# RoPE-sum step of the next batch's Q/K split moved from GpSimd to VectorE, with a new projection schedule and later score maxima

A Trainium2 kernel in raw Bass, reviewed for correctness before it was run.

## The reference

~~~python
import numpy as np
import jax
import jax.numpy as jnp
def _softmax(x, axis=-1):
    return jax.nn.softmax(x, axis=axis)
def _gelu(x):
    return jax.nn.gelu(x, approximate=True)
def _silu(x):
    return jax.nn.silu(x)
def _sigmoid(x):
    return jax.nn.sigmoid(x)
def _layernorm(x, axis=-1, eps=1e-05):
    m = jnp.mean(x, axis=axis, keepdims=True)
    v = jnp.var(x, axis=axis, keepdims=True)
    return (x - m) / jnp.sqrt(v + eps)
def _scatter_add(tgt, idx, src, axis=0):
    return tgt.at[idx].add(src)
def _segment_sum(src, seg, n):
    return jax.ops.segment_sum(src, seg, n)
kernel_name = 'mk_seq_postln_d1_jaxref_r8_39df27'
def setup_inputs(seed: int=0):
    np.random.seed(seed)
    _w = jnp.asarray
    def _L0_attn_setup():
        import jax, jax.numpy as jnp
        import numpy as np
        D_MODEL = 128
        NUM_HEADS = 16
        D_K = D_MODEL // NUM_HEADS
        ROPE_THETA = 10000.0
        def _apply_rope(t):
            S, dk = (t.shape[-2], t.shape[-1])
            inv_freq = 1.0 / ROPE_THETA ** (jnp.arange(0, dk, 2) / dk)
            angles = jnp.outer(jnp.arange(S), inv_freq)
            cos = jnp.repeat(jnp.cos(angles), 2, axis=-1).astype(t.dtype)
            sin = jnp.repeat(jnp.sin(angles), 2, axis=-1).astype(t.dtype)
            t_even = t[..., 0::2]
            t_odd = t[..., 1::2]
            t_rot = jnp.stack([-t_odd, t_even], axis=-1).reshape(t.shape)
            return t * cos + t_rot * sin
        key = jax.random.key(seed)
        kx, kq, kk, kv, ko = jax.random.split(key, 5)
        B, S = (4, 256)
        std = (2.0 / (D_MODEL + D_MODEL)) ** 0.5
        def w(k):
            return jax.random.truncated_normal(k, -3.0, 3.0, (D_MODEL, D_MODEL), jnp.float32) * std
        return {'x': jax.random.normal(kx, (B, S, D_MODEL), jnp.float32), 'Wq': w(kq), 'Wk': w(kk), 'Wv': w(kv), 'Wo': w(ko)}
    _L0_attn_in = _L0_attn_setup()
    def _L0_ffn_setup():
        import jax, jax.numpy as jnp
        import numpy as np
        B, S, H, E, F = (2, 256, 128, 8, 512)
        key = jax.random.key(seed)
        k1, k2, k3, k4 = jax.random.split(key, 4)
        h = jax.random.normal(k1, (B, S, H), dtype=jnp.float32)
        Wr = jax.random.normal(k2, (H, E), dtype=jnp.float32) / np.sqrt(H)
        W1 = jax.random.normal(k3, (E, H, F), dtype=jnp.float32) / np.sqrt(H)
        W2 = jax.random.normal(k4, (E, F, H), dtype=jnp.float32) / np.sqrt(F)
        return {'h': h, 'Wr': Wr, 'W1': W1, 'W2': W2}
    _L0_ffn_in = _L0_ffn_setup()
    _d = {'L0_attn_x': _L0_attn_in['x'], 'L0_attn_Wq': _L0_attn_in['Wq'], 'L0_attn_Wk': _L0_attn_in['Wk'], 'L0_attn_Wv': _L0_attn_in['Wv'], 'L0_attn_Wo': _L0_attn_in['Wo'], 'L0_ffn_Wr': _L0_ffn_in['Wr'], 'L0_ffn_W1': _L0_ffn_in['W1'], 'L0_ffn_W2': _L0_ffn_in['W2']}
    _x0 = _d['L0_attn_x']
    _d['L0_attn_x'] = jax.random.normal(jax.random.fold_in(jax.random.key(seed), 1), (4, 1024, 128), dtype=_x0.dtype)
    del _x0
    return _d
def reference(L0_attn_x, L0_attn_Wq, L0_attn_Wk, L0_attn_Wv, L0_attn_Wo, L0_ffn_Wr, L0_ffn_W1, L0_ffn_W2):
    def _L0_attn_ref(x, Wq, Wk, Wv, Wo):
        import jax, jax.numpy as jnp
        import numpy as np
        D_MODEL = 128
        NUM_HEADS = 16
        D_K = D_MODEL // NUM_HEADS
        ROPE_THETA = 10000.0
        def _apply_rope(t):
            S, dk = (t.shape[-2], t.shape[-1])
            inv_freq = 1.0 / ROPE_THETA ** (jnp.arange(0, dk, 2) / dk)
            angles = jnp.outer(jnp.arange(S), inv_freq)
            cos = jnp.repeat(jnp.cos(angles), 2, axis=-1).astype(t.dtype)
            sin = jnp.repeat(jnp.sin(angles), 2, axis=-1).astype(t.dtype)
            t_even = t[..., 0::2]
            t_odd = t[..., 1::2]
            t_rot = jnp.stack([-t_odd, t_even], axis=-1).reshape(t.shape)
            return t * cos + t_rot * sin
        B, S, D = x.shape
        H, dk = (NUM_HEADS, D_K)
        q = jnp.einsum('bsi,io->bso', x, Wq).reshape(B, S, H, dk).swapaxes(1, 2)
        k = jnp.einsum('bsi,io->bso', x, Wk).reshape(B, S, H, dk).swapaxes(1, 2)
        v = jnp.einsum('bsi,io->bso', x, Wv).reshape(B, S, H, dk).swapaxes(1, 2)
        q = _apply_rope(q)
        k = _apply_rope(k)
        scores = jnp.einsum('bhqd,bhkd->bhqk', q, k) / dk ** 0.5
        causal = jnp.tril(jnp.ones((S, S), dtype=bool))
        scores = jnp.where(causal, scores, -jnp.inf)
        attn = jax.nn.softmax(scores, axis=-1)
        out = jnp.einsum('bhqk,bhkd->bhqd', attn, v)
        out = out.swapaxes(1, 2).reshape(B, S, D)
        return jnp.einsum('bsi,io->bso', out, Wo)
    def _L0_ffn_ref(h, Wr, W1, W2):
        import jax, jax.numpy as jnp
        import numpy as np
        B, S, H, E, F = (2, 256, 128, 8, 512)
        g = jax.nn.softmax(h @ Wr, axis=-1)
        top2_w, top2_idx = jax.lax.top_k(g, 2)
        top2_w = top2_w / jnp.sum(top2_w, axis=-1, keepdims=True)
        hid = jax.nn.relu(jnp.einsum('bsh,ehf->bsef', h, W1))
        expert_out = jnp.einsum('bsef,efh->bseh', hid, W2)
        top2_out = jnp.take_along_axis(expert_out, top2_idx[..., None], axis=2)
        return jnp.sum(top2_out * top2_w[..., None], axis=2)
    x = L0_attn_x
    x = _layernorm(x + _L0_attn_ref(x, L0_attn_Wq, L0_attn_Wk, L0_attn_Wv, L0_attn_Wo), axis=-1)
    x = _layernorm(x + _L0_ffn_ref(x, L0_ffn_Wr, L0_ffn_W1, L0_ffn_W2), axis=-1)
    return x
_drawn_inputs = setup_inputs
def setup_inputs(seed=0):
    import zlib
    import numpy as np
    out = dict(_drawn_inputs(seed))
    spreads = {}
    factors = {}
    for name, (base, spread) in spreads.items():
        noise = np.random.default_rng([zlib.crc32(name.encode()), seed]).standard_normal(out[name].shape)
        drawn = base * np.exp(spread * noise) if base else spread * noise
        out[name] = jnp.asarray(drawn.astype(out[name].dtype))
    for name, factor in factors.items():
        out[name] = (out[name] * factor).astype(out[name].dtype)
    return out
~~~

## The kernel before

This version passed the check below.

Parts that the change does not touch are left out, as marked.

~~~python
from contextlib import ExitStack
import numpy as np
import concourse.bass as bass
from concourse import mybir
F32 = mybir.dt.float32
BF16 = mybir.dt.bfloat16
U32 = mybir.dt.uint32
ALU = mybir.AluOpType
ACT = mybir.ActivationFunctionType
AX = mybir.AxisListType
P = 128
D = 128
H = 16
DK = D // H
G = 4
NG = H // G
NEG = -3.0e38
EPS = 1e-5
SHIFT_AT = 96
SLOTS = 3
RING = 4
def score_items():
    out = []
    for half in range(2):
        for j in range(4 * half + 4):
            w = 512 - max(0, P * j - 512 * half)
            out += [(half, j, (0, 1, 2, 3))] if w <= 256 else [(half, j, (0, 1)), (half, j, (2, 3))]
    return out
def max_items():
    out = []
    for i in range(8):
        if i < 2:
            out.append((0, i, (0, 1, 2, 3)))
        elif i < 4:
            out += [(0, i, (0, 1)), (0, i, (2, 3))]
        else:
            out += [(1, i, (h,)) for h in range(G)]
    return out
E_ITEMS = score_items()
M_ITEMS = max_items()
NE, NM = len(E_ITEMS), len(M_ITEMS)
M_HALF = sum(1 for m in M_ITEMS if m[0] == 0)
E_HALF = sum(1 for e in E_ITEMS if e[0] == 0)
DIAGONAL = [j >= 4 * half for half, j, _ in E_ITEMS]
PV_GROUPS = sorted({(half, j) for half, j, _ in E_ITEMS})
PV_LAST = [max(n for n, e in enumerate(E_ITEMS) if e[:2] == g) for g in PV_GROUPS]
GROUP_OF = [PV_GROUPS.index(e[:2]) for e in E_ITEMS]
PV_PARTS = [1 if j == 0 else GROUP_OF.count(n) for n, (_, j) in enumerate(PV_GROUPS)]
NPV = len(PV_GROUPS)
IN_SLOT = ("E", "M", "MT", "N", "P", "AT", "O", "XT", "LG", "CT", "D")
LEAD = 7
M_FIXED = 120
LN_STEPS, CHOICE_STEPS, RANK_STEPS = 6, 24, 16
def maxima_of(db, g):
    items = [("M", db, g, m) for m in range(NM)]
    return items[:M_HALF + 3] + [("MT", db, g, 0)] + items[M_HALF + 3:]
def frame(db, g, maxima, extra, start=0, stop=NE, late=0):
    e_work = [0 if e < start + late else (512 - max(0, P * j - 512 * half)) * len(heads)
              for e, (half, j, heads) in enumerate(E_ITEMS[:stop])]
    m_work = [P * (M_ITEMS[m][1] + 1) * len(M_ITEMS[m][2]) + M_FIXED if kind == "M" else M_FIXED
              for kind, _, _, m in maxima]
    steps, n = [], 0
    for e in range(start, stop):
        share = sum(e_work[start:e + 1]) / sum(e_work[start:])
        while n < len(maxima) and sum(m_work[:n + 1]) <= share * sum(m_work) + 1:
            steps.append(maxima[n])
            n += 1
        steps.append(("E", db, g, e))
        steps += extra.get(e, [])
    return steps
def output_steps(db, g, first):
    before = {} if first else {2: [("C", *unit_before(db, g), 1)], 4: [("N", *unit_before(db, g), 1)]}
    if (db, g) == (1, 1):
        before[NE - 1] = [("MT", 1, 2, 1)]
    if not first and (db, g) != (0, 2):
        before[1] = [("MT", db, g, 1)]
    return {8: [("C", db, g, 0)], 10: [("N", db, g, 0)], **before}
def unit_before(db, g):
    return (db, g - 1) if g else (db - 1, NG - 1)
def merge(*plans):
    out = {}
    for plan in plans:
        for e, steps in plan.items():
            out[e] = out.get(e, []) + steps
    return out
def projection_plan():
    p = lambda *ms: [("P", 1, 0, m) for m in ms]
    split = lambda which, i: [("G", 1, which, i)]
    return {0: p(0), 1: p(1), 2: p(2), 4: split(0, 0), 5: p(3) + split(0, 1), 6: split(0, 2), 7: p(4) + split(0, 3),
            8: split(0, 4) + [("SQ", 1, 0, 0)], 9: split(1, 0), 10: split(1, 1), 11: split(1, 2) + p(5),
            12: split(1, 3), 13: split(1, 4) + [("SQ", 1, 0, 1), ("SK", 1, 0, 0)]}
def ending(db):
    one = lambda kind, m=0: (kind, db, 0, m)
    ln = [one("L", i) for i in range(LN_STEPS)]
    choice = [one("R", i) for i in range(CHOICE_STEPS)]
    rank = [one("K", i) for i in range(RANK_STEPS)]
    scatter = [one("S", t) for t in range(8)]
    frame0 = {5: [one("AT")], 7: [one("O")], 8: ln[0:3], 11: ln[3:5], 13: ln[5:6], 15: [one("XT")], 16: [one("LG")],
              17: choice[0:6], 18: choice[6:12], 19: choice[12:18]}
    frame1 = merge({0: choice[18:24], 2: [one("CT")], 17: [one("F")]},
                   {3 + i: rank[4 * i:4 * i + 4] for i in range(4)}, {7 + t: [scatter[t]] for t in range(8)})
    return frame0, frame1
def laid(*units):
    return [("V", 1, g, 0) for g in units]
def numbered(steps):
    out, n = [], 0
    steps = steps + [("D", 0, 0, i) for i in range(-sum(x[0] in IN_SLOT for x in steps) % SLOTS)]
    for step in steps:
        out.append((*step, n))
        n += step[0] in IN_SLOT
    return out, n
def units_2_3(last):
    if last:
        weights = {5: [("W2", 0, 0, 0)]}
        return frame(0, 2, maxima_of(0, 3), merge(output_steps(0, 2, False), weights)) + frame(0, 3, [], output_steps(0, 3, False))
    return (frame(0, 2, maxima_of(0, 3), merge(output_steps(0, 2, False), projection_plan()))
            + frame(0, 3, maxima_of(1, 0), merge(output_steps(0, 3, False), {
                0: [("SK", 1, 1, 0)], 6: laid(0), 7: laid(1), 8: laid(2), 10: [("SK", 1, 2, 0)]}), late=3))
def units_0_1():
    end0, end1 = ending(0)
    own = {6: [("SK", 1, 3, 0)], 8: laid(3)}
    return (frame(1, 0, maxima_of(1, 1), merge(output_steps(1, 0, False), end0, own))
            + frame(1, 1, maxima_of(1, 2), merge(output_steps(1, 1, False), end1)))
def steps_before():
    steps = [("P", 1, 0, m) for m in range(3)] + [("G", 1, 0, i) for i in range(5)] + [("SQ", 1, 0, 0)]
    steps += [("P", 1, 0, 3), ("P", 1, 0, 4)] + [("G", 1, 1, i) for i in range(5)] + [("SQ", 1, 0, 1)]
    steps += [("SK", 1, g, 0) for g in range(NG)] + [("P", 1, 0, 5)] + laid(*range(NG))
    first, second = maxima_of(1, 0), maxima_of(1, 1)
    extra = output_steps(1, 0, True)
    steps += first[:M_HALF + LEAD]
    steps += frame(1, 0, first[M_HALF + LEAD:], extra, stop=E_HALF)
    steps += second[:3] + [("MT", 1, 0, 1)] + second[3:LEAD]
    steps += frame(1, 0, second[LEAD:], extra, start=E_HALF)
    steps += frame(1, 1, maxima_of(1, 2), output_steps(1, 1, False))
    return numbered(steps)
def steps_of_batch(last):
    if not last:
        return numbered([("X", 1, 0, 0)] + units_2_3(False) + units_0_1())
    one = lambda kind, m=0: (kind, 0, 0, m)
    end = [("C", 0, NG - 1, 1), ("N", 0, NG - 1, 1), one("AT"), one("O")] + [one("L", i) for i in range(LN_STEPS)]
    end += [one("XT"), one("LG")] + [one("R", i) for i in range(CHOICE_STEPS)] + [one("CT")]
    end += [one("K", i) for i in range(RANK_STEPS)] + [one("S", t) for t in range(8)]
    return numbered(units_2_3(True) + end)
def build(nc, x, Wq, Wk, Wv, Wo, Wr, W1, W2, cos, sin, out):
    B, S, _ = x.shape
    E, _, F = W1.shape
    NT = S // P
    FC = F // P
    T = B * NT
    NTILES = 2 * T + E
    REGION = (T + 1) * P
    RT, RT_CNT = CHOICE_STEPS + RANK_STEPS, 17
    DW = D + 2
    SCALE = float(DK) ** -0.5
    assert S == 1024 and D == P and F == 512 and E == 8
    before, n_before = steps_before()
    body, n_body = steps_of_batch(False)
    tail, _ = steps_of_batch(True)
    assert n_before % SLOTS == 0 and n_body % SLOTS == 0
    ctx = ExitStack()
    with ctx:
        def sb(name, shape, dt=F32):
            return ctx.enter_context(nc.sbuf_tensor(name, shape, dt))
        def sem(name):
            return ctx.enter_context(nc.semaphore(name))
        slot = [ctx.enter_context(nc.psum_tensor(f"slot{i}", [P, 2, 512], F32)) for i in range(SLOTS)]
        opsum = [ctx.enter_context(nc.psum_tensor(f"opsum{i}", [P, 512], F32)) for i in range(2)]
# ... lines 168 to 185 left out
        x_rows = nc.dram_tensor("x_rows", ((E + 1) * REGION, DW), F32).ap()
        y_rows = nc.dram_tensor("y_rows", ((NTILES + E) * P, D), F32).ap()
        w2s = sb("w2s", [P, E, FC, D])
        attention = ctx.enter_context(ExitStack())
        def sb(name, shape, dt=F32):
            return attention.enter_context(nc.sbuf_tensor(name, shape, dt))
# ... lines 192 to 227 left out
        q_dram = nc.dram_tensor("q_dram", (B, H, 3, DK, S), BF16).ap()
        k_dram = nc.dram_tensor("k_dram", (B, H, 5, DK, S), BF16).ap()
# ... lines 230 to 239 left out
        vaug_done = sem("vaug_done")
        split_chain = sem("split_chain")
        parts_out = sem("parts_out")
        stack_in = [sem(f"stack_in{g}") for g in range(NG)]
        mparts_done = sem("mparts_done")
# ... lines 245 to 260 left out
        x1_kept = sem("x1_kept")
        x1_free = sem("x1_free")
        run_zero = sem("run_zero")
        x1_done = sem("x1_done")
# ... lines 265 to 275 left out
        N_TABLE = 17 + E
        N_CONSTS = 16 + 2 * NG
        phase = ctx.enter_context(ExitStack())
        block = phase.enter_context(nc.Block())
        def sections(eng, do):
            do(-1, before)
            with eng.Fori(0, B - 1) as b:
                do(b, body)
            do(B - 1, tail)
        def slot_of(b, n):
            if isinstance(b, int) and b < 0:
                return n % SLOTS, n // SLOTS
            return n % SLOTS, n_before // SLOTS + n // SLOTS + b * (n_body // SLOTS)
        def taken(eng, b, steps, kind, db, g, m):
            n = next(x[4] for x in steps if x[:4] == (kind, db, g, m))
            s, used = slot_of(b, n)
# ... lines 292 to 324 left out
        def split_step(eng, ops, bb, which, m):
            if m:
                eng.wait_ge(split_chain, 5 * (2 * bb + which) + m)
            if m == 0:
                ops.tensor_tensor(rope, tcos[:, :], tsin[:, :], ALU.add).then_inc(split_chain, 1)
            elif m == 2:
                ops.tensor_tensor(rest[:, :], rope, parts[:, which, 0, :], ALU.subtract).then_inc(split_chain, 1)
            else:
                ops.tensor_tensor(parts[:, which, 2, :], rest[:, :], parts[:, which, 1, :], ALU.subtract
                                  ).then_inc(split_chain, 1)
        @block.sync
        def _(sp):
# ... lines 337 to 343 left out
            def store_parts(bb, which):
                sp.wait_ge(split_chain, 5 * (2 * bb + which + 1))
                dram = (q_dram, k_dram)[which]
                for at in range(dram.shape[2]):
                    sp.dma_start(dram[bb, :, at], parts[:, which, at % 3, :]).then_inc(parts_out, 16)
            def load_stack(bb, g):
                sp.wait_ge(parts_out, 128 * bb + 128)
                heads = slice(G * g, G * g + G)
                for r in range(3):
# ... lines 353 to 368 left out
            def section(b, steps):
                for kind, db, g, m, n in steps:
                    if kind == "SQ":
                        store_parts(b + db, m)
                    if kind == "SK":
                        if steps is before:
                            sp.wait_ge(zeroed[g], 2)
                        else:
# ... lines 377 to 389 left out
        def _(pe):
# ... lines 391 to 393 left out
            def pv_group(b, steps, db, g, n, part):
# ... lines 395 to 398 left out
                if part == 0:
                    taken(pe, b, steps, "E", db, g, PV_LAST[n])
                if first == 0 and DIAGONAL[PV_LAST[n]]:
                    pe.wait_ge(masked, sum(DIAGONAL) * u + sum(DIAGONAL[:PV_LAST[n] + 1]))
# ... lines 403 to 414 left out
            def fill(b, steps, kind, db, g, m, n):
                s, used = slot_of(b, n)
                ps = slot[s]
                if not (steps is before and n < SLOTS):
                    pe.wait_ge(left[s], used)
                at = lambda t: ps[:, t // 4, P * (t % 4):P * (t % 4) + P]
                if kind == "P" and m == 0:
                    for t in range(NT):
                        src = xall[:, t, :] if steps is before else xnext[:, t, :]
                        if steps is not before and t == 0:
                            pe.wait_ge(xnext_done, b + 1)
                        mm = nc.tensor.transpose(at(t), src, ident[:, :])
                elif kind == "P":
                    if m == 1:
                        taken(pe, b, steps, "P", 1, 0, 0)
                        pe.wait_ge(w_in, 96)
                        pe.wait_ge(wrot, 4)
# ... lines 432 to 440 left out
                elif kind == "M":
                    half, i, heads = M_ITEMS[m]
                    if m == 0:
                        pe.wait_ge(stack_in[g], 16 * 9 * (b + db + 1))
                        if steps is before and g == 0:
                            pe.wait_ge(consts, N_CONSTS)
                    keys = P * (i + 1)
                    for h in heads:
                        for c in range(0, keys, 512):
# ... lines 450 to 452 left out
                            mm = nc.tensor.matmul(ps[:, bank, col:col + w], stq[g][0:SHIFT_AT, half, h, P * (i % 4):P * (i % 4) + P],
                                                  stk[g][0:SHIFT_AT, h, c:c + w], start=True, stop=not diag,
                                                  skip_group_check=True)
                            if diag:
                                mm = nc.tensor.matmul(ps[:, bank, col + w - P:col + w], identb[:, :], maskb[:, :],
                                                      start=False, stop=True, skip_group_check=True)
                elif kind == "MT":
                    taken(pe, b, steps, "M", db, g, NM - 1 if m else M_HALF - 1)
                    mm = nc.tensor.transpose(ps[0:16, 0, 0:P], negm[:, g % 2, m, :], ident[:, :])
                elif kind == "E":
# ... lines 463 to 475 left out
                elif kind == "AT":
                    taken(pe, b, steps, "N", 0, NG - 1, 1)
                    for t in range(NT):
                        mm = nc.tensor.transpose(at(t), attn[:, t, :], ident[:, :])
# ... lines 480 to 483 left out
                elif kind == "LG":
                    taken(pe, b, steps, "XT", 0, 0, 0)
                    pe.wait_ge(wr_in, 16)
                    for t in range(NT):
# ... lines 488 to 495 left out
                elif kind == "O":
                    taken(pe, b, steps, "AT", 0, 0, 0)
                    for t in range(NT):
                        mm = nc.tensor.matmul(at(t), attnT[:, P * t:P * t + P], wo[:, :], start=True, stop=True,
# ... lines 500 to 504 left out
            def section(b, steps):
                waiting = []
                for kind, db, g, m, n in steps:
                    if kind == "C":
                        while waiting and waiting[0] < (db, g, NPV if m else 4):
                            pv_group(b, steps, *waiting.pop(0))
                    if kind not in IN_SLOT:
                        continue
                    if kind == "E":
                        while waiting:
                            wdb, wg, group, part = waiting[0]
                            item = PV_LAST[group]
                            late = part == 1 or DIAGONAL[item] and PV_PARTS[group] == 1
                            if NE * (NG * (db - wdb) + g - wg) + m - item < 2 + late:
                                break
                            pv_group(b, steps, *waiting.pop(0))
                    fill(b, steps, kind, db, g, m, n)
                    if kind == "E":
                        if m in PV_LAST:
                            group = PV_LAST.index(m)
                            waiting += [(db, g, group, part) for part in range(PV_PARTS[group])]
                for group in waiting:
                    pv_group(b, steps, *group)
            sections(pe, section)
        @block.scalar
        def _(act):
            act.sem_inc(osb_done, 2)
            def section(b, steps):
                for kind, db, g, m, n in steps:
                    s, used = slot_of(b, n)
                    flat = slot[s][:, :, :].rearrange("p a c -> p (a c)")
                    if kind == "P" and m == 0:
                        act.wait_ge(filled[s], used + 1)
                        nc.scalar.activation(xT[:, :], flat, ACT.Copy).then_inc(left[s], 1)
                    if kind == "P" and m == 5:
                        act.wait_ge(filled[s], used + 1)
                        if steps is not before:
                            act.wait_ge(vaug_done, NG * (b + 1))
                        nc.scalar.activation(vraw[:, :, :].rearrange("p a c -> p (a c)"), flat,
                                             ACT.Copy).then_inc(left[s], 1)
                    if kind == "E":
                        half, j, heads = E_ITEMS[m]
                        if not (steps is before and g == 0 and m < RING):
                            e = m - RING
                            act.wait_ge(pv_done, 2 + NPV * (NG * (b + db) + g + e // NE) + GROUP_OF[e % NE])
                        act.wait_ge(filled[s], used + 1)
                        wide = width(half, j) * len(heads) // 2
                        nc.scalar.activation(probs[m % RING][:, :, 0:wide], slot[s][:, :, 0:wide], ACT.Exp,
                                             scale=SCALE).then_inc(left[s], 1)
                    if kind == "C":
                        act.wait_ge(pv_done, 1 + NPV * (NG * (b + db) + g) + (NPV if m else 4))
                        nc.scalar.activation(osb[:, m, :], opsum[m][:, :], ACT.Copy).then_inc(osb_done, 1)
                    if kind == "G" and m in (1, 3):
                        act.wait_ge(split_chain, 5 * (2 * (b + db) + g) + m)
                        nc.scalar.activation(parts[:, g, m // 2, :], rope if m == 1 else rest[:, :],
                                             ACT.Copy).then_inc(split_chain, 1)
                    if kind == "R" and m == 2:
                        act.wait_ge(rt_chain, RT * b + 2)
                        nc.scalar.activation(rt[1][:, :, :], rt[0][:, :, :], ACT.Exp).then_inc(rt_exp, 1)
                    if kind == "XT":
                        act.wait_ge(x1_done, b + 1)
                        nc.scalar.activation(x1[1][:, :, 0:D], x1[0][:, :, 0:D], ACT.Copy).then_inc(x1_twin, 1)
                    if kind in ("AT", "XT"):
                        act.wait_ge(filled[s], used + 1)
                        nc.scalar.activation(attnT[:, :], flat, ACT.Copy).then_inc(left[s], 1)
            sections(act, section)
        @block.vector
        def _(dve):
            two_ones = float(np.array([0x3F803F80], np.uint32).view(np.float32)[0])
            keys = [stk[g].rearrange("p h k -> p (h k)").bitcast(F32) for g in range(NG)]
            def stack_keys(g):
                nc.vector.memset(keys[g], 0.0).then_inc(keys_zeroed, 1)
                dve.wait_ge(keys_zeroed, g + 1)
                nc.vector.memset(keys[g][SHIFT_AT:SHIFT_AT + 3, :], two_ones).then_inc(zeroed[g], 1)
            stack_keys(0)
            dve.wait_ge(w_in, 96)
            for w, r in ((wq, wqr), (wk, wkr)):
                pair = w[:, :].rearrange("p (c two) -> p c two", two=2)
                rot = r[:, :].rearrange("p (c two) -> p c two", two=2)
                nc.vector.tensor_scalar(rot[:, :, 0], pair[:, :, 1], -1.0, None, ALU.mult).then_inc(wrot, 1)
                nc.vector.tensor_copy(rot[:, :, 1], pair[:, :, 0]).then_inc(wrot, 1)
            def section(b, steps):
                for kind, db, g, m, n in steps:
                    s, used = slot_of(b, n)
                    ps = slot[s]
                    flat = ps[:, :, :].rearrange("p a c -> p (a c)")
                    if kind == "P" and 1 <= m < 5:
                        dve.wait_ge(filled[s], used + 1)
                        if m in (1, 3) and not (steps is before and m == 1):
                            which = (m - 3) // 2
                            dve.wait_ge(split_chain, 5 * (2 * (b + db) + which) + 1)
                        if m % 2:
                            nc.vector.tensor_tensor(tcos[:, :], flat, cosT[:, :], ALU.mult).then_inc(left[s], 1)
                        else:
                            nc.vector.tensor_tensor(tsin[:, :], flat, sinT[:, :], ALU.mult).then_inc(left[s], 1)
                    if kind == "SQ" and steps is before and m == 1:
                        for unit in range(1, NG):
                            stack_keys(unit)
                    if kind == "G" and m % 2 == 0 and steps is before:
                        if m == 0:
                            taken(dve, b, steps, "P", 1, 0, 2 * g + 1)
                            taken(dve, b, steps, "P", 1, 0, 2 * g + 2)
                        split_step(dve, nc.vector, b + db, g, m)
                    if kind == "M":
                        half, i, heads = M_ITEMS[m]
                        dve.wait_ge(filled[s], used + 1)
                        keys = P * (i + 1)
                        out_ = negm[:, g % 2, half, :].rearrange("p (j a q) -> p a j q", a=2, j=2)
                        q = i % 4
                        if len(heads) == G:
                            src = ps[:, :, 0:2 * keys].rearrange("p a (j k) -> p a j k", j=2)
                            dst = out_[:, :, :, q]
                        elif len(heads) == 2:
                            src = ps[:, :, 0:keys]
                            dst = out_[:, :, heads[0] // 2, q]
                        else:
                            src = flat[:, 0:keys]
                            dst = out_[:, heads[0] % 2, heads[0] // 2, q:q + 1]
                        nc.vector.tensor_reduce(dst, src, AX.X, ALU.max, negate=True).then_inc(left[s], 1)
                    if kind == "MT":
                        dve.wait_ge(filled[s], used + 1)
                        if not (steps is before and g == 0):
                            dve.wait_ge(mparts_done, 2 * (NG * (b + db) + g - 1) + m + 1)
                        nc.vector.tensor_copy(mrow[:, m, :], ps[0:16, 0, 0:P]).then_inc(left[s], 1)
                    if kind == "N":
                        u = NG * (b + db) + g
                        dve.wait_ge(filled[s], used + 1)
                        view = ps[:, 0, :].rearrange("p (t h c) -> p t h c", t=4, h=G)
                        nc.vector.reciprocal(rsum[:, m, :, :], view[:, :, :, DK]).then_inc(dve_recip, 1)
                        dve.wait_ge(dve_recip, 2 * u + m + 1)
                        nc.vector.tensor_tensor(
                            attn[:, 4 * m:4 * m + 4, G * DK * g:G * DK * (g + 1)].rearrange("p t (h c) -> p t h c", h=G),
                            view[:, :, :, 0:DK], rsum[:, m, :, :].unsqueeze(3).to_broadcast([P, 4, G, DK]),
                            ALU.mult).then_inc(left[s], 1)
                    if kind == "O":
                        dve.wait_ge(filled[s], used + 1)
                        nc.vector.tensor_tensor(res, ps[:, :, :].rearrange("p a (c d) -> p (a c) d", d=D),
                                                xall[:, tokens(b), :], ALU.add).then_inc(left[s], 1)
                    if kind == "L":
                        if m == 0:
                            taken(dve, b, steps, "O", 0, 0, 0)
                        layer_norm(dve, b, res, sq, m)
                        if m == LN_STEPS - 1:
                            dve.wait_ge(x1_free, b + 1)
                            nc.vector.tensor_tensor(x1[0][:, :, 0:D], res, bc(stat[:, 3, :]), ALU.mult).then_inc(x1_done, 1)
                    if kind == "LG":
# ... lines 651 to 653 left out
                    if kind == "R":
                        if m == 0:
                            taken(dve, b, steps, "LG", 0, 0, 0)
                        choose(b, m)
                        if m == 0:
                            dve.wait_ge(x1_done, b + 1)
                            settled()
                            nc.vector.tensor_copy(xall[:, tokens(b), :], x1[0][:, :, 0:D]).then_inc(x1_kept, 1)
                    if kind == "CT":
# ... lines 663 to 665 left out
                    if kind == "K":
                        if m == 0:
                            taken(dve, b, steps, "CT", 0, 0, 0)
                        rank(b, m)
                    if kind == "X":
                        dve.wait_ge(x_rest_in, 16)
                        dve.wait_ge(vaug_done, NG * (b + 1))
                        settled()
                        nc.vector.tensor_copy(xnext[:, :, :], xall[:, tokens(b + 1), :]).then_inc(xnext_done, 1)
                    if kind == "D":
                        dve.wait_ge(filled[s], used + 1)
                        dve.sem_inc(left[s], 1)
            def settled():
                dve.sem_inc(dve_settled, 1)
            def over_experts(s_):
# ... lines 681 to 790 left out
        def _(pool):
            pool.sem_inc(x1_free, 1)
            nc.gpsimd.memset(ident[:, :], 0.0).then_inc(ident_done, 1)
            pool.wait_ge(ident_done, 1)
# ... lines 795 to 815 left out
                                    pattern=[[1, P]], channel_multiplier=-1).then_inc(consts, 1)
            nc.gpsimd.tensor_copy(tile_no[:, :], counts[:, :]).then_inc(consts, 1)
            nc.gpsimd.tensor_copy(y_of[:, :, :], y_row[:, :, :]).then_inc(consts, 1)
            pool.wait_ge(consts, 13)
            nc.gpsimd.tensor_scalar(first_rows[:, :], tile_no[:, 0:E], float(REGION), 0.0, ALU.mult, ALU.add
                                    ).then_inc(consts, 1)
            nc.gpsimd.tensor_scalar(rev[:, :], tile_no[:, 0:E], -1.0, float(E), ALU.mult, ALU.add
                                    ).then_inc(consts, 1)
            nc.gpsimd.memset(tinfo[:, :, :], 0).then_inc(consts, 1)
            for g in range(NG):
                nc.gpsimd.memset(vaug[g][:, :, :, :], 0.0).then_inc(consts, 1)
            pool.wait_ge(consts, 16 + NG)
            for g in range(NG):
                nc.gpsimd.memset(vaug[g][:, :, :, DK:DK + 1], 1.0).then_inc(consts, 1)
            pool.wait_ge(consts, N_CONSTS)
            def settled():
                pool.sem_inc(pool_settled, 1)
            def lay_v(g):
                settled()
                nc.gpsimd.tensor_copy(vaug[g][:, :, :, 0:DK],
                                      vraw[:, :, G * DK * g:G * DK * (g + 1)].rearrange("p t (h c) -> p t h c", h=G)
                                      ).then_inc(vaug_done, 1)
            def split_max(u, first, m):
                if not first:
                    pool.wait_ge(mrow_in[m], 48 * u)
                k = 3 * (2 * u + m)
                a, r, p = mrow[:, m, :], mrest[:, m, :], mparts[:, m]
                settled()
                nc.gpsimd.tensor_copy(p[:, 0, :], a).then_inc(max_chain, 1)
                pool.wait_ge(max_chain, k + 1)
                nc.gpsimd.tensor_tensor(r, a, p[:, 0, :], ALU.subtract).then_inc(max_chain, 1)
                nc.gpsimd.tensor_tensor(p[:, 1, :], a, p[:, 0, :], ALU.subtract).then_inc(max_chain, 1)
                pool.wait_ge(max_chain, k + 3)
                nc.gpsimd.tensor_tensor(p[:, 2, :], r, p[:, 1, :], ALU.subtract).then_inc(mparts_done, 1)
            def section(b, steps):
                for kind, db, g, m, n in steps:
                    if kind == "G" and m % 2 == 0 and steps is not before:
                        if m == 0:
                            taken(pool, b, steps, "P", 1, 0, 2 * g + 2)
                            pool.wait_ge(parts_out, 128 * (b + db))
                        split_step(pool, nc.gpsimd, b + db, g, m)
                    if kind == "V":
                        if (steps is before or steps is body) and g == 0:
                            taken(pool, b, steps, "P", 1, 0, 5)
                        if steps is not before:
                            pool.wait_ge(pv_done, 1 + NPV * (NG * b + g + 1))
                        lay_v(g)
                    if kind == "MT":
                        taken(pool, b, steps, "MT", db, g, m)
                        split_max(NG * (b + db) + g, steps is before and g == 0, m)
                    if kind == "E" and DIAGONAL[m]:
                        half, j, heads = E_ITEMS[m]
                        taken(pool, b, steps, "E", db, g, m)
                        w = width(half, j)
                        if len(heads) == G:
                            v = probs[m % RING][:, :, 0:2 * w].rearrange("p a (j q) -> p a j q", j=2)[:, :, :, 0:P]
                            pattern = [[0, 2], [0, 2], [1, P]]
                        else:
                            v = probs[m % RING][:, :, 0:P]
                            pattern = [[0, 2], [1, P]]
                        settled()
                        nc.gpsimd.affine_select(out=v, in_=v, compare_op=ALU.is_ge, fill=0.0, base=0,
                                                pattern=pattern, channel_multiplier=-1).then_inc(masked, 1)
                    if kind == "L" and m == 3:
                        norm_squares(pool, b, res, sq)
                    if kind == "L" and m == 5:
                        norm_power(pool, b)
                    if kind == "S":
                        if m == 0:
                            pool.wait_ge(rt_chain, RT * b + RT)
                            settled()
                            pool.wait_ge(x1_twin, b + 1)
                            settled()
                        for k in range(2):
                            nc.gpsimd.indirect_dma_start(
                                x_rows, bass.IndirectOffsetOnAxis(ap=xr[:, k, m:m + 1], axis=0), x1[k][:, m, :], None
                            ).then_inc(scattered, 16)
                    if kind == "F":
                        pool.wait_ge(scattered, 16 * 2 * NT * (b + 1))
                        pool.sem_inc(x1_free, 1)
            sections(pool, section)
        phase.close()
        attention.close()
        experts = ctx.enter_context(ExitStack())
        def sb(name, shape, dt=F32):
            return experts.enter_context(nc.sbuf_tensor(name, shape, dt))
        XB, SB = 8, 4
# ... lines 903 to 939 left out
        def there(k):
            return not isinstance(k, int) or 0 <= k < NTILES
        def after_first(k, n):
            return not isinstance(k, int) or k >= n
        @block.sync
        def _(sp):
# ... lines 946 to 1001 left out
        @block.scalar
        def _(act):
            act.wait_ge(we_in, 16)
            def step(k, u, r):
                if there(k):
                    e = act.value_load(tinfo[0:1, 0, bass.ds(k, 1)], min_val=0, max_val=E - 1)
                    if after_first(k, SB):
                        act.wait_ge(hid_made, k - SB + 1)
                        act.sem_inc(act_settled, 1)
                    nc.scalar.activation(w1e[u % SB][:, :], w1s[:, bass.ds(e, 1), :].rearrange("p e f -> p (e f)"),
                                         ACT.Copy).then_inc(w1_there, 1)
                if there(k - 2):
                    act.wait_ge(hid_made, k - 1)
                    nc.scalar.activation(hid[(u - 2) % SB][:, :], hid_ps[(u - 2) % SB], ACT.Relu).then_inc(hid_out, 1)
            tile_loop(act, step, 2)
            for b in range(B):
                act.wait_ge(mixed, 4 * b + 4)
                nc.scalar.activation(yk[b][:, 0], yk[b][:, 1], ACT.Square).then_inc(squared, 1)
        @block.vector
# ... lines 1021 to 1077 left out
def rope_tables(S):
    inv = (1.0 / 10000.0 ** (np.arange(0, DK, 2, dtype=np.float32) / np.float32(DK))).astype(np.float32)
    angles = np.outer(np.arange(S, dtype=np.float32), inv).astype(np.float32)
    lay = lambda t: np.ascontiguousarray(np.tile(np.repeat(t.astype(np.float32), 2, axis=-1).T, (H, 1)))
    return lay(np.cos(angles)), lay(np.sin(angles))
_INS = ["L0_attn_x", "L0_attn_Wq", "L0_attn_Wk", "L0_attn_Wv", "L0_attn_Wo", "L0_ffn_Wr", "L0_ffn_W1", "L0_ffn_W2"]
def kernel(**inputs):
# ... lines 1085 to 1087 left out
    B, S, _ = inputs["L0_attn_x"].shape
# ... lines 1089 to 1091 left out
    for name, a in given.items():
        arrays[f"in_{name}_dram"] = a
        args.append(nc.dram_tensor(f"in_{name}_dram", a.shape, mybir.dt.from_np(a.dtype), kind="ExternalInput").ap())
    out = nc.dram_tensor("out_0_dram", (B, S, D), F32, kind="ExternalOutput").ap()
# ... lines 1096 to 1099 left out
~~~

## The change

In the loop body, the sum `rope = tcos + tsin` for the next batch's Q and K moves from the Pool engine to the Vector engine, which produced both operands. Pool keeps only the two subtractions of the three-way bf16 split. Waits that Pool used to hold, or got from its own program order, are restated: `parts_out` on ScalarE, and `x1_free` and `split_chain` on VectorE. The projection steps are spread again over the score items of unit 2, and the next batch's maxima start at item 6 of unit 3 instead of item 3.

~~~diff
--- before.py
+++ after.py
@@ -47,9 +47,9 @@
 GROUP_OF = [PV_GROUPS.index(e[:2]) for e in E_ITEMS]
 PV_PARTS = [1 if j == 0 else GROUP_OF.count(n) for n, (_, j) in enumerate(PV_GROUPS)]
 NPV = len(PV_GROUPS)
 IN_SLOT = ("E", "M", "MT", "N", "P", "AT", "O", "XT", "LG", "CT", "D")
-LEAD = 7
+LEAD, LATE = 7, 6
 M_FIXED = 120
 LN_STEPS, CHOICE_STEPS, RANK_STEPS = 6, 24, 16
 def maxima_of(db, g):
     items = [("M", db, g, m) for m in range(NM)]
@@ -85,11 +85,11 @@
     return out
 def projection_plan():
     p = lambda *ms: [("P", 1, 0, m) for m in ms]
     split = lambda which, i: [("G", 1, which, i)]
-    return {0: p(0), 1: p(1), 2: p(2), 4: split(0, 0), 5: p(3) + split(0, 1), 6: split(0, 2), 7: p(4) + split(0, 3),
-            8: split(0, 4) + [("SQ", 1, 0, 0)], 9: split(1, 0), 10: split(1, 1), 11: split(1, 2) + p(5),
-            12: split(1, 3), 13: split(1, 4) + [("SQ", 1, 0, 1), ("SK", 1, 0, 0)]}
+    return {0: p(0), 1: p(1), 2: p(2), 3: split(0, 0), 4: split(0, 1), 5: split(0, 2), 7: split(0, 3) + p(3),
+            8: split(0, 4) + [("SQ", 1, 0, 0)] + p(4), 10: split(1, 0), 11: split(1, 1) + p(5), 12: split(1, 2),
+            13: split(1, 3), 14: split(1, 4) + [("SQ", 1, 0, 1), ("SK", 1, 0, 0)]}
 def ending(db):
     one = lambda kind, m=0: (kind, db, 0, m)
     ln = [one("L", i) for i in range(LN_STEPS)]
     choice = [one("R", i) for i in range(CHOICE_STEPS)]
@@ -114,9 +114,9 @@
         weights = {5: [("W2", 0, 0, 0)]}
         return frame(0, 2, maxima_of(0, 3), merge(output_steps(0, 2, False), weights)) + frame(0, 3, [], output_steps(0, 3, False))
     return (frame(0, 2, maxima_of(0, 3), merge(output_steps(0, 2, False), projection_plan()))
             + frame(0, 3, maxima_of(1, 0), merge(output_steps(0, 3, False), {
-                0: [("SK", 1, 1, 0)], 6: laid(0), 7: laid(1), 8: laid(2), 10: [("SK", 1, 2, 0)]}), late=3))
+                0: [("SK", 1, 1, 0)], 6: laid(0), 7: laid(1), 8: laid(2), 10: [("SK", 1, 2, 0)]}), late=LATE))
 def units_0_1():
     end0, end1 = ending(0)
     own = {6: [("SK", 1, 3, 0)], 8: laid(3)}
     return (frame(1, 0, maxima_of(1, 1), merge(output_steps(1, 0, False), end0, own))
@@ -554,8 +554,10 @@
                     if kind == "C":
                         act.wait_ge(pv_done, 1 + NPV * (NG * (b + db) + g) + (NPV if m else 4))
                         nc.scalar.activation(osb[:, m, :], opsum[m][:, :], ACT.Copy).then_inc(osb_done, 1)
                     if kind == "G" and m in (1, 3):
+                        if m == 1 and steps is not before:
+                            act.wait_ge(parts_out, 128 * (b + db))
                         act.wait_ge(split_chain, 5 * (2 * (b + db) + g) + m)
                         nc.scalar.activation(parts[:, g, m // 2, :], rope if m == 1 else rest[:, :],
                                              ACT.Copy).then_inc(split_chain, 1)
                     if kind == "R" and m == 2:
@@ -599,12 +601,17 @@
                             nc.vector.tensor_tensor(tsin[:, :], flat, sinT[:, :], ALU.mult).then_inc(left[s], 1)
                     if kind == "SQ" and steps is before and m == 1:
                         for unit in range(1, NG):
                             stack_keys(unit)
-                    if kind == "G" and m % 2 == 0 and steps is before:
+                    if kind == "G" and (m == 0 or m % 2 == 0 and steps is before):
                         if m == 0:
+                            if steps is not before:
+                                dve.wait_ge(x1_free, b + 1)
                             taken(dve, b, steps, "P", 1, 0, 2 * g + 1)
+                            settled()
                             taken(dve, b, steps, "P", 1, 0, 2 * g + 2)
+                            if g == 1 and steps is not before:
+                                dve.wait_ge(split_chain, 5 * (2 * (b + db) + 1))
                         split_step(dve, nc.vector, b + db, g, m)
                     if kind == "M":
                         half, i, heads = M_ITEMS[m]
                         dve.wait_ge(filled[s], used + 1)
@@ -848,12 +855,9 @@
                 pool.wait_ge(max_chain, k + 3)
                 nc.gpsimd.tensor_tensor(p[:, 2, :], r, p[:, 1, :], ALU.subtract).then_inc(mparts_done, 1)
             def section(b, steps):
                 for kind, db, g, m, n in steps:
-                    if kind == "G" and m % 2 == 0 and steps is not before:
-                        if m == 0:
-                            taken(pool, b, steps, "P", 1, 0, 2 * g + 2)
-                            pool.wait_ge(parts_out, 128 * (b + db))
+                    if kind == "G" and m in (2, 4) and steps is not before:
                         split_step(pool, nc.gpsimd, b + db, g, m)
                     if kind == "V":
                         if (steps is before or steps is body) and g == 0:
                             taken(pool, b, steps, "P", 1, 0, 5)
~~~

## The check

The check is the build for the chip, then a run in the instruction-level simulator with its race detector on. The run must end, and the outputs must be finite and agree with the reference within bounds. The ways it can end:

A. it passes
B. a data race: two accesses to the same memory (SBUF, PSUM or DRAM) that nothing orders, a PSUM bank conflict among them
C. a semaphore race: a wait that different increments can meet, or an increment or clear that is not ordered with a wait and can change what the wait sees
D. deadlock or hang: instructions wait on each other for ever, whether the build finds the cycle, the simulator stops, or the run times out
E. NaN or inf turns up in an output or on the way
F. wrong values: finite, but they differ from the reference by more than the check allows
G. a read of memory that was never written or still holds another tile's data, or an access out of bounds
H. the build refuses the kernel: no space, an operand or instruction that the hardware rules do not allow, or a check of the builder such as low-precision accumulation
I. the chip stops the program with an error

## The review, before the run

**`rope`, highest risk.** Its declaration is not shown. The new `dve.wait_ge(x1_free, b + 1)` suggests that it shares storage with `x1`, where Pool's own `F` step used to give the order.
- Count: one increment at Pool's start plus one `F` per finished trip gives b+1 when trip b begins. Trip 0 needs 1 and has it.
- `F` follows the wait on `scattered`. The scatters follow `x1_twin` and the full `rt_chain`, so ScalarE's copy and the PE's transposes of `x1` are covered too.
- K's sum overwrites Q's `rope`, which ScalarE reads at m=1 and Pool at m=2. `dve.wait_ge(split_chain, 5 * (2 * (b + db) + 1))` requires all five Q steps. In trip 0 that is 15: ten from the prologue and five from Q.
- Q's sum overwrites the previous K `rope` without a direct wait. VectorE has already run `M` reductions that depend on PE, `stack_in`, `parts_out` and the complete previous chain. In trip 0 the prologue's m=2 and m=4 ran on VectorE itself.
- The later `x1` write at `L` m=5 follows `M` steps of the new batch, so Pool's and ScalarE's `rope` reads are done by then.

**`tcos` and `tsin`.** VectorE writes and reads both. The two `taken` waits cover completion of both products before the sum. This matters because VectorE program order alone does not make a read-after-write safe (the Trainium skill, "VectorE: DVE Perf Modes"). P3 overwrites `tcos` only after `split_chain` reaches 5·2·(b+1)+1, which the Q sum supplies. P3 is at item 7 and that sum at item 3.

**`parts`.** ScalarE m=1 is the first writer of each group and now waits for `parts_out >= 128 * (b + db)`. Three Q and five K stores of 16 make 128 per batch, so the count is exact. Pool's m=4 write inherits the order through m=1, m=2 and m=3. At g=1 the current Q stores may already be adding, but the g=0 wait has established that threshold. Pool's old wait had the same shape.

**`rest`.** Pool m=2 writes it, ScalarE m=3 reads it, and Pool m=4 reads it after `split_chain` passes m=3. The next m=2 is later in Pool's stream and waits for a higher `split_chain` count, which this m=4's increment is needed to reach. The handover from VectorE's prologue is covered by the chain count.

**`split_chain` counts.** There is exactly one increment per step: VectorE m=0, ScalarE 1 and 3, Pool 2 and 4. The guards `m == 0 or m % 2 == 0 and steps is before` and `m in (2, 4) and steps is not before` neither duplicate nor drop a step.

**Deadlock.** With NE=20, the new order is Q split at 3, 4, 5, 7, 8; P3 at 7; P4 at 8; K split at 10 to 14. Each new wait names an earlier step of the common list or a previous trip. VectorE's stall at item 10 needs Pool's m=4 at item 8, and no Pool step before that needs a later VectorE step.

**Slots.** The six P steps remain, and padding still makes `n_body` a multiple of 3. `taken` looks up the new positions.

**`LATE = 6`.** Zero work before item 6 emits no maxima there. The share reaches 1 at item 19, so all 22 maxima and the `MT` are emitted. `MT(1,0,0)` moves from before item 9 to before item 11, so it now follows `SK(1,2,0)` on SP. The hidden `SK` wait should concern unit 2, already finished.

**Builder rules.** `settled()` separates the two slot waits, so at most two waits precede each VectorE instruction. Existing instructions already carry two. ScalarE's m=1 also has two, as `E` does. `settled` is bound before `section` runs.

**Numerics.** The same fp32 sum and the same three-part split are used; operands and shapes are unchanged.

Least trust: the hidden alias of `rope`, and whether `x1_free` covers every user of those bytes.

A 0.86, B 0.05, C 0.02, D 0.03, E 0.005, F 0.015, G 0.005, H 0.01, I 0.005

Forecast: A

## The result

The version passed the check.

## An earlier try

An earlier version of this change failed with a semaphore race:

~~~text
SemaphoreRace: DVE (I-4443) increments semaphore 118:split_chain from 15 to 16 and is not ordered after Pool (I-5465)'s wait for it >= 14, which can be met by Activation (I-3500) (incremented it to 14) and also by this update: on hardware the wait may pass after either.
~~~

From that version to this one:

~~~diff
--- before.py
+++ after.py
@@ -81,20 +81,20 @@
     out = {}
     for plan in plans:
         for e, steps in plan.items():
             out[e] = out.get(e, []) + steps
     return out
 def projection_plan():
     p = lambda *ms: [("P", 1, 0, m) for m in ms]
     split = lambda which, i: [("G", 1, which, i)]
     return {0: p(0), 1: p(1), 2: p(2), 3: split(0, 0), 4: split(0, 1), 5: split(0, 2), 7: split(0, 3) + p(3),
-            8: split(0, 4) + [("SQ", 1, 0, 0)] + p(4), 9: split(1, 0), 10: split(1, 1), 11: split(1, 2) + p(5),
-            12: split(1, 3), 13: split(1, 4) + [("SQ", 1, 0, 1), ("SK", 1, 0, 0)]}
+            8: split(0, 4) + [("SQ", 1, 0, 0)] + p(4), 10: split(1, 0), 11: split(1, 1) + p(5), 12: split(1, 2),
+            13: split(1, 3), 14: split(1, 4) + [("SQ", 1, 0, 1), ("SK", 1, 0, 0)]}
 def ending(db):
     one = lambda kind, m=0: (kind, db, 0, m)
     ln = [one("L", i) for i in range(LN_STEPS)]
     choice = [one("R", i) for i in range(CHOICE_STEPS)]
     rank = [one("K", i) for i in range(RANK_STEPS)]
     scatter = [one("S", t) for t in range(8)]
     frame0 = {5: [one("AT")], 7: [one("O")], 8: ln[0:3], 11: ln[3:5], 13: ln[5:6], 15: [one("XT")], 16: [one("LG")],
               17: choice[0:6], 18: choice[6:12], 19: choice[12:18]}
     frame1 = merge({0: choice[18:24], 2: [one("CT")], 17: [one("F")]},
@@ -604,19 +604,19 @@
                             stack_keys(unit)
                     if kind == "G" and (m == 0 or m % 2 == 0 and steps is before):
                         if m == 0:
                             if steps is not before:
                                 dve.wait_ge(x1_free, b + 1)
                             taken(dve, b, steps, "P", 1, 0, 2 * g + 1)
                             settled()
                             taken(dve, b, steps, "P", 1, 0, 2 * g + 2)
                             if g == 1 and steps is not before:
-                                dve.wait_ge(split_chain, 5 * 2 * (b + db) + 3)
+                                dve.wait_ge(split_chain, 5 * (2 * (b + db) + 1))
                         split_step(dve, nc.vector, b + db, g, m)
                     if kind == "M":
                         half, i, heads = M_ITEMS[m]
                         dve.wait_ge(filled[s], used + 1)
                         keys = P * (i + 1)
                         out_ = negm[:, g % 2, half, :].rearrange("p (j a q) -> p a j q", a=2, j=2)
                         q = i % 4
                         if len(heads) == G:
                             src = ps[:, :, 0:2 * keys].rearrange("p a (j k) -> p a j k", j=2)
~~~

## Which parts matter

Each of these was run through the same check:

- the change without its part at lines 558 to 558 (from `act.wait_ge(split_chain, 5 * (2 * (b + db) + g) + m)`) of the kernel before: passed the check
- the change without its part at lines 603 to 607 (from `if kind == "G" and m % 2 == 0 and steps is before:`) of the kernel before: deadlocked ("DeadlockException: Deadlock detected! / simulate(): machine quiescent with 20 timeline(s) still parked — deadlock: /   core 0 I-1411: parked on DeviceAcquire { device: Engine { engine: PE, component: WAIT_STAGE }, role: OTHER, parts: DeviceParts { mask: 65535, mode: 0 } }")
- the change without its part at lines 852 to 855 (from `if kind == "G" and m % 2 == 0 and steps is not before:`) of the kernel before: failed with a data race ("RaceCondition: Single-core race (core 0) / WRITE(wide_rope) without proper synchronization with prior op WRITE(wide_rope) which is DVE instruction #109, but this WRITE is only synchronized with DVE instructions through #107. / Prior Instruction I-4379 : DVE TensorTensor wait:S[left2]>=R[DVE_tmp_4365] out=[dt.float32@wide_rope_set:[[1040, 128], [1, 1024]]] in=[dt.float32@tcos_set:[[1024, 128], [1, 1024]], dt.float32@tsin_set:[[1024, 128], [1, 1024]]] op=AluOpType.add  update:S[split_chain]++1")

## Why

The change holds because each order that Pool used to give through its own stream is either restated or already carried by another chain. The counts below use the first body trip, `b` = 0 and `db` = 1. The prologue has then left `split_chain` at 10.

**K's sum against Q's chain.** The Q steps raise `split_chain` to 11 (VectorE), 12 (ScalarE), 13 (Pool), 14 (ScalarE) and 15 (Pool). Before its last step, Pool waits for 5·2+4 = 14. VectorE now holds K's sum with `dve.wait_ge(split_chain, 5 * (2 * (b + db) + 1))`, which is 15.

The earlier try waited for `5 * 2 * (b + db) + 3`, which is 13. That was enough for `rope`, since both readers of Q's `rope` have finished at 13. It was not enough for the semaphore. K's increment could arrive before ScalarE's m=3 increment and meet Pool's wait for 14, so Pool could read `parts[:, which, 1, :]` before it was written.

The tool reported this: the VectorE increment "is not ordered after Pool (I-5465)'s wait for it >= 14". At 15, Pool's own m=4 increment has landed, so its wait has passed. The same edit moved the K split from items 9–13 to 10–14. The new threshold explains the cure, but the two were not run apart.

**One owner for m=0.** VectorE takes it through `m == 0 or m % 2 == 0 and steps is before`, and Pool keeps `m in (2, 4) and steps is not before`. The runs with a part left out show both sides.

- With Pool's old block kept, both engines sum into `rope`. The run failed with two unordered writes to `wide_rope`.
- With VectorE's old block kept, no engine does m=0 in the body. In code order the sum belongs at item 3 and ScalarE's m=1 at item 4. ScalarE then waits for `split_chain` to reach 11 while it stays at 10, and P3 on VectorE at item 7 waits for 11 as well. The run deadlocked. The one timeline printed is on PE, so the chain from ScalarE and VectorE to PE is read from the code.

**`parts` reuse.** ScalarE's new `act.wait_ge(parts_out, 128 * (b + db))` is correct but not needed for this check: the version without it passed. The code shows another path. `load_stack` for the batch before waits for `128 * bb + 128`, the same number. PE waits for `stack_in[g]` before its `M` fills, and ScalarE waits for `filled[s]` on later `E` items of that batch before it reaches the G step.

**Q's sum against the previous K chain.** The same route covers VectorE. `store_parts` waits for the whole K chain before it stores. `load_stack` waits for those stores, PE for the loads, and VectorE for `filled[s]` at the `M` steps of that batch.

**`rope` and `x1`.** The race message gives `wide_rope_set` a row of 1040 elements, and `NT` times `DW` is 8·130 = 1040. That fits storage shared with `x1` but does not prove it. If it is shared, `dve.wait_ge(x1_free, b + 1)` keeps the sum behind the scatters that Pool's `F` step waits for. Whether another path would order them is not run.

The evidence also leaves open whether the `settled()` between the two `taken` waits is needed, and what `LATE` = 6 and the new item positions do for correctness: not run.

## On a chip

The pass says nothing about speed on trn2, and no chip run is shown. The Trainium skill's page "SBUF — State Buffer" says a VectorE instruction with two SBUF inputs contends with GpSimd instructions that read SBUF, so whether moving the sum to VectorE pays is open.

## The review in hindsight

The forecast was right. The step that decided it was the count for `dve.wait_ge(split_chain, 5 * (2 * (b + db) + 1))`: "In trip 0 that is 15: ten from the prologue and five from Q." The check that each step has exactly one owner was also right, and the two runs with a block left out bear it out.

The reason given for the count was incomplete. The review justified the wait only by the readers of `rope`, "which ScalarE reads at m=1 and Pool at m=2", and those are done at 13. It did not say why 13 would fail. Setting the K sum's increment beside `eng.wait_ge(split_chain, 5 * (2 * bb + which) + m)` at m=4, which is 14, shows it without a run.

"ScalarE m=1 is the first writer of each group and now waits" treats the `parts_out` wait as the thing that orders the reuse. Under `rope` the review had traced `parts_out` through `stack_in` and PE to VectorE's `M` steps, but it did not apply that path to ScalarE's reuse of `parts`; the version without the new wait passed.

"Existing instructions already carry two" under builder rules agrees with the printed code, where VectorE's `MT` copy and ScalarE's `E` activation each follow two waits; what limit the builder sets on waits is not printed. The least trust went to the `rope` alias, while the place that had really failed before was the `split_chain` threshold.

## What to carry to other kernels

When a step of a chain counted on one semaphore moves to another engine, check two things for its wait: that the buffer's readers are done, and that its increment cannot stand in for one that another engine still waits for. The second can demand a higher count, here 15 rather than 13. When ownership moves, check both guards together: an overlap gave a data race here, and a gap gave a deadlock. A restated wait may be redundant, so look for a chain that already carries the order before naming it as the protection.
